# A change to a kernel

A Trainium2 kernel in Tile. Each change is traced through the code before it is run; then its result is given, and at the end why.

## The inputs

From the reference program:

~~~python
kernel_name = 'mk_metaformer_d2_conv_nchw128_e9d46f'
~~~

The reference program's inputs, by name, type and shape:

~~~text
x: float32 [4, 128, 64, 64]
L0_conv_Wq: float32 [128, 128]
L0_conv_bq: float32 [128]
L0_conv_Wk: float32 [128, 128]
L0_conv_bk: float32 [128]
L0_conv_Wv: float32 [128, 128]
L0_conv_bv: float32 [128]
L0_conv_Wo: float32 [128, 128]
L0_conv_bo: float32 [128]
L0_conv_off_dw_w: float32 [32, 1, 7, 7]
L0_conv_off_dw_b: float32 [32]
L0_conv_ln_w: float32 [32]
L0_conv_ln_b: float32 [32]
L0_conv_off_pw_w: float32 [2, 32]
L0_conv_rpe_w: float32 [128, 1, 3, 3]
L0_conv_rpe_b: float32 [128]
L0_ffn_W: float32 [128, 128]
L0_ffn_V: float32 [128, 128]
L0_ffn_gamma: float32 [128]
L0_ffn_beta: float32 [128]
L1_conv_W_in: float32 [8, 128, 512]
L1_conv_conv_w: float32 [8, 256, 4]
L1_conv_conv_b: float32 [8, 256]
L1_conv_W_xproj: float32 [8, 256, 40]
L1_conv_W_dt: float32 [8, 8, 256]
L1_conv_b_dt: float32 [8, 256]
L1_conv_A_log: float32 [8, 256, 16]
L1_conv_D_skip: float32 [8, 256]
L1_conv_W_out: float32 [8, 256, 128]
L1_conv_rms_w: float32 [8, 128]
L1_ffn_gate_w: float32 [64, 128]
L1_ffn_gate_b: float32 [64]
L1_ffn_weight1: float32 [64, 129, 512]
L1_ffn_weight2: float32 [64, 513, 128]
~~~

## The kernel

This version passes the check below. Parts that the changes do not touch are left out, as marked.

~~~python
from contextlib import ExitStack
import concourse.bass as bass
import concourse.tile as tile
from concourse import mybir
from concourse._compat import with_exitstack
from concourse.masks import make_identity
F32 = mybir.dt.float32
AF = mybir.ActivationFunctionType
ALU = mybir.AluOpType
AX = mybir.AxisListType
EXP_LN = "natural_log_exp_and_others"
PSUM = bass.MemoryType.PSUM
DRAM = bass.MemoryType.DRAM
P = 128
B = 4
H = W = 64
L = H * W
G = 4
HD = P // G
K = 7
BLK = 512
ROWS = BLK // W
NBLK = L // BLK
TC = 16
KR, KC = ROWS + K - 1, TC + K - 1
NKEY = KR * KC
CH_ROWS = (5, 5, 4)
CHK = CH_ROWS[0] * KC
NPAD = len(CH_ROWS) * CHK
DEPTH = 8
NH = 2
DI = NH * P
# ... lines 33 to 42 stand in the diff
RT = 128
V_BQ, V_BK, V_BV, V_BO, V_DWB, V_LNW, V_LNB, V_RPEB, V_GAMMA, V_BETA, V_GATEB, V_N = range(12)
class Ops:
    def __init__(self, nc, const):
        self.nc = nc
        self.ident = const.tile([P, P], F32, name="ident")
        make_identity(nc, self.ident)
        self.avg = const.tile([P, P], F32, name="avg")
        nc.vector.memset(self.avg, 1.0 / P)
        self.one = const.tile([P, 1], F32, name="one")
        nc.vector.memset(self.one, 1.0)
        self.eps5 = const.tile([P, 1], F32, name="eps5")
        nc.vector.memset(self.eps5, 1e-5)
        self.eps6 = const.tile([P, 1], F32, name="eps6")
        nc.vector.memset(self.eps6, 1e-6)
    def rstd(self, out, var, eps):
        self.nc.scalar.activation(out, var, AF.Ln, bias=eps)
        self.nc.scalar.activation(out, out, AF.Exp, scale=-0.5)
    def norm(self, out, x, n, avg, eps, work, psum, tag="mm"):
        nc = self.nc
        mean = psum.tile([P, n], F32, tag=tag, name="mean")
        nc.tensor.matmul(mean, avg, x, start=True, stop=True)
        xm = work.tile([P, n], F32, tag="xm", name="xm")
        nc.vector.tensor_tensor(xm, x, mean, ALU.subtract)
        sq = work.tile([P, n], F32, tag="sq", name="sq")
        nc.gpsimd.tensor_tensor(sq, xm, xm, ALU.mult)
        var = psum.tile([P, n], F32, tag=tag, name="var")
        nc.tensor.matmul(var, avg, sq, start=True, stop=True)
        r = work.tile([P, n], F32, tag="rstd", name="rstd")
        self.rstd(r, var, eps)
        shape = list(out.shape)
        if len(shape) == 3:
            xm = xm.rearrange("p (a b) -> p a b", a=shape[1])
            r = r.rearrange("p (a b) -> p a b", a=shape[1])
        nc.gpsimd.tensor_tensor(out, xm, r, ALU.mult)
def rows(ap, a=ROWS):
    return ap.rearrange("p (a b) -> p a b", a=a)
def conv_layer(tc, ops, I, x1_d, wx_d, stats):
    nc = tc.nc
    with ExitStack() as ctx:
        c = ctx.enter_context(tc.tile_pool(name="l0c", bufs=1))
        big = ctx.enter_context(tc.tile_pool(name="l0big", bufs=1))
        w = ctx.enter_context(tc.tile_pool(name="l0w", bufs=2))
        ps = ctx.enter_context(tc.tile_pool(name="l0ps", bufs=3, space=PSUM))
        ps_l = ctx.enter_context(tc.tile_pool(name="l0psl", bufs=2, space=PSUM))
        ps_t = ctx.enter_context(tc.tile_pool(name="l0pst", bufs=2, space=PSUM))
        ps_a = ctx.enter_context(tc.tile_pool(name="l0psa", bufs=1, space=PSUM))
        vec = c.tile([P, V_N], F32, name="vec")
        nc.sync.dma_start(out=vec, in_=I["vec"])
        proj = c.tile([P, 5, P], F32, name="proj")
        nc.sync.dma_start(out=proj, in_=I["proj"])
        wq, wk, wv, wo, wf = (proj[:, i, :] for i in range(5))
        dww = c.tile([P, K * K], F32, name="dww")
        nc.sync.dma_start(out=dww, in_=I["dw"])
        rpe = c.tile([P, 9], F32, name="rpe")
        nc.sync.dma_start(out=rpe, in_=I["rpe"])
        offw = c.tile([P, 2, P], F32, name="offw")
        nc.sync.dma_start(out=offw, in_=I["offw"])
        mask = c.tile([P, 9, NKEY], F32, name="mask")
        nc.sync.dma_start(out=mask, in_=I["mask"])
# ... lines 103 to 109 left out
        for t in range(9):
            nc.vector.tensor_scalar(rwo[:, t, :], wo, rpe[:, t : t + 1], None, ALU.mult)
# ... lines 112 to 115 left out
        scale = HD**-0.5
        for b in range(B):
# ... lines 118 to 120 left out
            qp = big.tile([P, H + 6, W + 6], F32, tag="qp", name="qp", bufs=2)
# ... lines 122 to 128 left out
            for i in range(NBLK):
                r = i * ROWS
                xb = w.tile([P, BLK], F32, tag="xb", name="xb")
                nc.sync.dma_start(out=xb, in_=I["x"][:, b, i * BLK : (i + 1) * BLK])
                ops.norm(xn[:, r : r + ROWS, 0:W], xb, BLK, ops.avg, ops.eps6, w, ps)
                pq = ps.tile([P, BLK], F32, tag="mm", name="pq")
                nc.tensor.matmul(rows(pq), wq, xn[:, r : r + ROWS, 0:W], start=True, stop=True)
                nc.scalar.activation(
                    qp[:, r + 3 : r + 3 + ROWS, 3 : W + 3], rows(pq), AF.Identity, bias=col(V_BQ)
                )
                nc.vector.tensor_scalar(
# ... lines 140 to 143 left out
                    ALU.add,
                )
            for i in range(NBLK):
                r = i * ROWS
                acc = w.tile([P, BLK], F32, tag="acc", name="acc")
                nc.vector.tensor_scalar(
                    rows(acc), qp[:, r : r + ROWS, 0:W], dww[:, 0:1], col(V_DWB), ALU.mult, ALU.add
                )
                for t in range(1, K * K):
                    dy, dx = divmod(t, K)
                    nc.vector.scalar_tensor_tensor(
# ... lines 155 to 158 left out
                        ALU.mult,
                        ALU.add,
                    )
                on = w.tile([P, BLK], F32, tag="on", name="on")
                ops.norm(on, acc, BLK, gavg, ops.eps6, w, ps)
                nc.scalar.activation(on, on, AF.Gelu, bias=col(V_LNB), scale=col(V_LNW))
                frac = []
                for ax in range(2):
                    po = ps.tile([P, BLK], F32, tag="mm", name="po")
                    nc.tensor.matmul(po, offw[:, ax, :], on, start=True, stop=True)
                    f = w.tile([P, BLK], F32, tag=f"frac{ax}", name="f")
                    nc.scalar.activation(f, po, AF.Tanh)
                    nc.gpsimd.tensor_scalar(f, f, 0.5, 0.5, ALU.mult, ALU.add)
# ... lines 172 to 174 left out
                for dy, eng in ((0, nc.gpsimd), (1, nc.vector)):
# ... lines 176 to 178 left out
                    eng.tensor_tensor(rows(t), right, left, ALU.subtract)
                    eng.tensor_tensor(rows(t), rows(t), fx, ALU.mult)
                    eng.tensor_tensor(rows(t), rows(t), left, ALU.add)
# ... lines 182 to 192 left out
            for i in range(NBLK):
# ... lines 194 to 196 left out
                for j in range(W // TC):
# ... lines 198 to 211 left out
                    last = CH_ROWS[2] * KC
# ... lines 213 to 216 left out
                    for g in range(G):
# ... lines 218 to 226 left out
                        lg = w.tile([P, NKEY], F32, tag="lg", name="lg")
                        nc.vector.tensor_tensor(lg, pl, mask[:, m, :], ALU.add)
                        nc.vector.tensor_reduce(
                            top[:, g : g + 1], lg, AX.X, ALU.max, negate=True
                        )
                        nc.gpsimd.tensor_scalar(
                            top[:, g : g + 1], top[:, g : g + 1], scale, None, ALU.mult
# ... lines 234 to 236 left out
                        nc.scalar.activation(
                            ex[:, 0:NKEY],
                            lg,
                            AF.Exp,
                            bias=top[:, g : g + 1],
                            scale=scale,
                            accum_out=tot[:, g : g + 1],
                        )
                        pt = ps_t.tile([P, 3, P], F32, tag="tr", name="pt")
                        for n in range(3):
                            nc.tensor.transpose(
                                pt[:CHK, n, :], ex[:, n * CHK : (n + 1) * CHK], ops.ident
                            )
                        at = w.tile([P, 3, P], F32, tag="at", name="at")
                        nc.scalar.copy(at[:CHK], pt[:CHK])
                        for n, nr in enumerate(CH_ROWS):
                            nc.tensor.matmul(
                                pa[:, ch],
                                at[: nr * KC, n, :],
# ... lines 256 to 261 left out
                    nc.vector.tensor_tensor(
                        att.rearrange("p (g d) -> p g d", g=G),
                        pa.rearrange("p (g d) -> p g d", g=G),
                        tot.unsqueeze(2).to_broadcast([P, G, HD]),
                        ALU.mult,
                    )
                    pt = ps_t.tile([P, 3, P], F32, tag="tr", name="pt")
                    nc.tensor.transpose(pt[:, 0, :], att, ops.ident)
                    nc.vector.tensor_scalar(
                        sblk[:, :, j * TC : (j + 1) * TC],
                        pt[:, 0, :].rearrange("p (a b) -> p a b", a=ROWS),
                        col(V_RPEB),
                        None,
                        ALU.add,
                    )
                po = ps.tile([P, BLK], F32, tag="mm", name="po")
                nc.tensor.matmul(
                    po, wo, sblk.rearrange("p a b -> p (a b)"), start=True, stop=False
                )
                for t in range(9):
                    dy, dx = divmod(t, 3)
                    nc.tensor.matmul(
                        rows(po),
# ... lines 285 to 289 left out
                here = (slice(None), b, slice(i * BLK, (i + 1) * BLK))
                xr = w.tile([P, BLK], F32, tag="xb", name="xr")
                nc.sync.dma_start(out=xr, in_=I["x"][here])
                x1 = w.tile([P, BLK], F32, tag="x1", name="x1")
                nc.vector.scalar_tensor_tensor(x1, po, col(V_BO), xr, ALU.add, ALU.add)
                nc.sync.dma_start(out=x1_d[here], in_=x1)
                tn = w.tile([P, BLK], F32, tag="on", name="tn")
                ops.norm(tn, x1, BLK, ops.avg, ops.eps5, w, ps)
                pw = ps.tile([P, BLK], F32, tag="mm", name="pw")
                nc.tensor.matmul(pw, wf, tn, start=True, stop=True)
                wx = w.tile([P, BLK], F32, tag="wx", name="wx")
                nc.scalar.copy(wx, pw)
                nc.vector.bn_stats(stats[:, b * NBLK + i, :], wx)
                nc.sync.dma_start(out=wx_d[here], in_=wx)
def recurrence(tc, ops, I, stats, wx_d, x1_d, x2_d):
    nc = tc.nc
    with ExitStack() as ctx:
        c = ctx.enter_context(tc.tile_pool(name="rc", bufs=1))
        w = ctx.enter_context(tc.tile_pool(name="rw", bufs=3))
        ps = ctx.enter_context(tc.tile_pool(name="rps", bufs=2, space=PSUM))
        vt = c.tile([P, P], F32, name="vt")
        nc.sync.dma_start(out=vt, in_=I["V"])
        vec = c.tile([P, V_N], F32, name="vec")
        nc.sync.dma_start(out=vec, in_=I["vec"])
        mv = c.tile([P, 2], F32, name="mv")
        nc.vector.bn_aggr(mv, stats.rearrange("p n s -> p (n s)"))
        sc = c.tile([P, 1], F32, name="sc")
        ops.rstd(sc, mv[:, 1:2], ops.eps5)
        nc.vector.tensor_tensor(sc, sc, vec[:, V_GAMMA : V_GAMMA + 1], ALU.mult)
        sh = c.tile([P, 1], F32, name="sh")
        nc.vector.tensor_tensor(sh, mv[:, 0:1], sc, ALU.mult)
        nc.vector.tensor_tensor(sh, vec[:, V_BETA : V_BETA + 1], sh, ALU.subtract)
        y0 = c.tile([P, B], F32, name="y0")
        nc.vector.memset(y0, 0.0)
        before = y0
        for n in range(L // RT):
            here = (slice(None), slice(None), slice(n * RT, (n + 1) * RT))
            wx = w.tile([P, B, RT], F32, tag="wx", name="wx")
            nc.sync.dma_start(out=wx, in_=wx_d[here])
            x1 = w.tile([P, B, RT], F32, tag="x1", name="x1")
            nc.sync.dma_start(out=x1, in_=x1_d[here])
            nc.vector.tensor_scalar(wx, wx, sc, sh, ALU.mult, ALU.add)
            p = ps.tile([P, RT, B], F32, tag="p", name="p")
            nc.tensor.matmul(
                p, ops.ident, wx.rearrange("p b t -> p t b"), start=True, stop=False,
                skip_group_check=True,
            )
            y = w.tile([P, RT, B], F32, tag="y", name="y")
            for t in range(RT):
                nc.tensor.matmul(
                    p[:, t, :], vt, before, start=False, stop=True, skip_group_check=True
                )
                nc.scalar.activation(y[:, t, :], p[:, t, :], AF.Sigmoid)
                before = y[:, t, :]
            nc.gpsimd.tensor_tensor(x1, x1, y.rearrange("p t b -> p b t"), ALU.add)
            nc.sync.dma_start(out=x2_d[here], in_=x1)
W_CONV, W_D, W_MADE = 0, DC * DI, DC * DI + NH * P
W_Z, W_X, W_DT, W_OUT, W_GIVEN = 0, DI, DI + NH * P, 2 * DI + NH * P, 2 * DI + 2 * NH * P
def mamba_weights(tc, ops, I, made_d):
    nc = tc.nc
    with tc.tile_pool(name="mw", bufs=2) as w:
        skip = w.tile([P, DEPTH, NH], F32, name="skip", bufs=1)
        nc.sync.dma_start(out=skip, in_=I["m_skip"])
        for l in range(DEPTH):
            wi = w.tile([P, DI], F32, tag="wi", name="wi")
            nc.sync.dma_start(out=wi, in_=I["m_in"][l])
            taps = w.tile([P, DC, DI], F32, tag="taps", name="taps")
            nc.sync.dma_start(out=taps, in_=I["m_taps"][l].partition_broadcast(P))
            made = w.tile([P, W_MADE], F32, tag="made", name="made")
            for t in range(DC):
                nc.gpsimd.tensor_tensor(
                    made[:, W_CONV + t * DI : W_CONV + (t + 1) * DI], wi, taps[:, t, :], ALU.mult
                )
            for h in range(NH):
                nc.vector.tensor_scalar(
                    made[:, W_D + h * P : W_D + (h + 1) * P],
                    ops.ident,
                    skip[:, l, h : h + 1],
                    None,
# ... lines 369 to 386 stand in the diff
        nc.sync.dma_start(out=bdt, in_=I["m_bdt"])
        rmsw = c.tile([P, DEPTH], F32, name="rmsw")
        nc.sync.dma_start(out=rmsw, in_=I["m_rms"])
        A = c.tile([P, DEPTH, NH, NS], F32, name="A")
# ... lines 391 to 557 stand in the diff
    with ExitStack() as ctx:
        c = ctx.enter_context(tc.tile_pool(name="ec", bufs=1))
        big = ctx.enter_context(tc.tile_pool(name="eb", bufs=1))
        w = ctx.enter_context(tc.tile_pool(name="ew", bufs=2))
        wt = ctx.enter_context(tc.tile_pool(name="ewt", bufs=4))
        ps = ctx.enter_context(tc.tile_pool(name="eps", bufs=4, space=PSUM))
        ps_t = ctx.enter_context(tc.tile_pool(name="epst", bufs=2, space=PSUM))
        gate = c.tile([P, 2, P], F32, name="gate")
        nc.sync.dma_start(out=gate, in_=I["gate"])
        vec = c.tile([P, V_N], F32, name="vec")
        nc.sync.dma_start(out=vec, in_=I["vec"])
        b1 = c.tile([P, NHC, E], F32, name="b1")
        nc.sync.dma_start(out=b1, in_=I["b1"])
        b2 = c.tile([P, E], F32, name="b2")
        nc.sync.dma_start(out=b2, in_=I["b2"])
        pooled = c.tile([P, E, B], F32, name="pooled")
        picks = [big.tile([P, L], F32, name=f"pick{i}") for i in range(B // 2)]
        for pr in range(B // 2):
            lg = big.tile([P, L], F32, tag="lg", name="lg")
            tok = [big.tile([P, NT, P], F32, tag=f"tok{i}", name="tok") for i in range(2)]
            for i in range(NBLK):
                pg = ps.tile([P, BLK], F32, tag="pg", name="pg", bufs=2)
                for k in range(2):
                    x3 = w.tile([P, BLK], F32, tag="x3", name="x3")
                    nc.sync.dma_start(
                        out=x3, in_=x3_d[:, 2 * pr + k, i * BLK : (i + 1) * BLK]
                    )
                    t = w.tile([P, BLK], F32, tag="t", name="t")
                    ops.norm(t, x3, BLK, ops.avg, ops.eps5, w, ps, tag="mm")
                    nc.tensor.matmul(pg, gate[:, k, :], t, start=k == 0, stop=k == 1)
                    pt = ps_t.tile([P, 4, P], F32, tag="pt", name="pt")
                    for n in range(4):
                        nc.tensor.transpose(pt[:, n, :], t[:, n * P : (n + 1) * P], ops.ident)
                    nc.scalar.copy(tok[k][:, 4 * i : 4 * i + 4, :], pt)
                nc.vector.tensor_scalar(
                    lg[:, i * BLK : (i + 1) * BLK], pg, vec[:, V_GATEB : V_GATEB + 1], None, ALU.add
                )
            top = w.tile([P, 8], F32, tag="top", name="top")
            nc.vector.max(out=top, in_=lg)
            neg = w.tile([P, 1], F32, tag="neg", name="neg")
            nc.vector.tensor_scalar(neg, top[:, 0:1], -1.0, None, ALU.mult)
            tot = w.tile([P, 1], F32, tag="tot", name="tot")
            nc.scalar.activation(lg, lg, AF.Exp, bias=neg, accum_out=tot)
            nc.vector.reciprocal(tot, tot)
            nc.vector.tensor_scalar(lg, lg, tot, None, ALU.mult)
            best = w.tile([P, 8], F32, tag="best", name="best")
            nc.vector.max(out=best, in_=lg)
            rest = big.tile([P, L], F32, tag="rest", name="rest")
            nc.vector.match_replace(out=rest, in_to_replace=best, in_values=lg, imm_value=0.0)
            nc.gpsimd.tensor_tensor(picks[pr], lg, rest, ALU.subtract)
            pk = big.tile([P, NT, P], F32, tag="pk", name="pk")
            for q in range(NT // 4):
                pt = ps_t.tile([P, 4, P], F32, tag="pt", name="pt")
                for n in range(4):
                    o = (4 * q + n) * P
                    nc.tensor.transpose(pt[:, n, :], picks[pr][:, o : o + P], ops.ident)
                nc.scalar.copy(pk[:, 4 * q : 4 * q + 4, :], pt)
            for k in range(2):
                pp = ps.tile([P, E], F32, tag="mm", name="pp")
# ... lines 617 to 622 left out
        ohT = c.tile([P, B, E], F32, name="ohT")
        NE = 16
        for q in range(E // NE):
            ph = ps.tile([P, NE, NHC, B], F32, tag="mm", name="ph")
            for n in range(NE):
                e = q * NE + n
                w1 = wt.tile([P, HID], F32, tag="w1", name="w1")
                nc.sync.dma_start(out=w1, in_=I["w1"][e, 0:P, :])
                for k in range(NHC):
                    nc.tensor.matmul(
                        ph[:, n, k, :], w1[:, k * P : (k + 1) * P], pooled[:, e, :],
                        start=True, stop=True,
                    )
            hid = w.tile([P, NE, NHC, B], F32, tag="hid", name="hid")
            for k in range(NHC):
                nc.vector.tensor_tensor(
                    hid[:, :, k, :],
                    ph[:, :, k, :],
                    b1[:, k, q * NE : (q + 1) * NE].unsqueeze(2).to_broadcast([P, NE, B]),
                    ALU.add,
                )
            nc.scalar.activation(hid, hid, AF.Gelu)
            po = ps.tile([P, NE, B], F32, tag="mm", name="po")
            for n in range(NE):
                e = q * NE + n
                w2 = wt.tile([P, NHC, P], F32, tag="w2", name="w2")
                nc.sync.dma_start(
                    out=w2, in_=I["w2"][e, 0:HID, :].rearrange("(k p) o -> p k o", p=P)
                )
                for k in range(NHC):
                    nc.tensor.matmul(
                        po[:, n, :], w2[:, k, :], hid[:, n, k, :],
                        start=k == 0, stop=k == NHC - 1,
                    )
            for b in range(B):
                nc.vector.tensor_tensor(
                    ohT[:, b, q * NE : (q + 1) * NE], po[:, :, b], b2[:, q * NE : (q + 1) * NE],
                    ALU.add,
                )
        for pr in range(B // 2):
            pt = ps_t.tile([P, 4, P], F32, tag="pt", name="pt")
            nc.tensor.transpose(
                pt[:, 0, :], ohT[:, 2 * pr : 2 * pr + 2, :].rearrange("p b e -> p (b e)"), ops.ident
            )
            for k in range(2):
                b = 2 * pr + k
                oh = w.tile([P, P], F32, tag="oh", name="oh")
                nc.vector.memset(oh, 0.0)
                nc.vector.tensor_copy(oh[k * E : (k + 1) * E, :], pt[k * E : (k + 1) * E, 0, :])
                for i in range(NBLK):
                    here = (slice(None), b, slice(i * BLK, (i + 1) * BLK))
                    po = ps.tile([P, BLK], F32, tag="mm", name="po")
                    nc.tensor.matmul(
                        po, oh, picks[pr][:, i * BLK : (i + 1) * BLK], start=True, stop=True
                    )
                    x3 = w.tile([P, BLK], F32, tag="x3", name="x3")
                    nc.sync.dma_start(out=x3, in_=x3_d[here])
                    nc.vector.tensor_tensor(x3, x3, po, ALU.add)
                    nc.sync.dma_start(out=out[here], in_=x3)
@with_exitstack
def tile_kernel(ctx: ExitStack, tc: tile.TileContext, I, out):
    nc = tc.nc
    const = ctx.enter_context(tc.tile_pool(name="const", bufs=1))
    dram = ctx.enter_context(tc.tile_pool(name="scratch", bufs=1, space=DRAM))
    nc.scalar.preload_act_table_set(EXP_LN)
    ops = Ops(nc, const)
    stats = const.tile([P, B * NBLK, 6], F32, name="stats")
    x1_d = dram.tile([P, B, L], F32, name="x1_d")
    x2_d = dram.tile([P, B, L], F32, name="x2_d")
    x3_d = dram.tile([P, B, L], F32, name="x3_d")
    wx_d = dram.tile([P, B, L], F32, name="wx_d")
    made_d = dram.tile([DEPTH, P, W_MADE], F32, name="made_d")
# ... lines 695 to 701 stand in the diff
    def seen(first, count, window, size):
        start = min(max(first - K // 2, 0), size - window)
        q = np.arange(first, first + count)
        k = np.arange(start, start + window)
        lo = np.clip(q - K // 2, 0, size - K)[:, None]
        return (k[None] >= lo) & (k[None] < lo + K)
    r = [seen(f, ROWS, KR, H) for f in (0, ROWS, H - ROWS)]
    c = [seen(f, TC, KC, W) for f in (0, TC, W - TC)]
    m = np.stack([np.einsum("ak,bl->abkl", x, y).reshape(P, NKEY) for x in r for y in c], axis=1)
    return np.where(m, np.float32(0), np.float32(-1e30)).astype(np.float32)
def layouts(a):
    import numpy as np
    def halves(v):
        return np.moveaxis(v.reshape(DEPTH, NH, P, *v.shape[2:]), 2, 0)
    f = {k: np.asarray(v) for k, v in a.items()}
    o = {}
    o["x"] = f["x"].reshape(B, P, L).transpose(1, 0, 2)
    o["proj"] = np.stack(
        [f[n].T for n in ("L0_conv_Wq", "L0_conv_Wk", "L0_conv_Wv", "L0_conv_Wo", "L0_ffn_W")],
        axis=1,
    )
    o["V"] = f["L0_ffn_V"].T
    vec = [f[f"L0_conv_b{n}"] for n in "qkvo"]
    vec += [np.tile(f[f"L0_conv_{n}"], G) for n in ("off_dw_b", "ln_w", "ln_b")]
    vec += [f["L0_conv_rpe_b"], f["L0_ffn_gamma"], f["L0_ffn_beta"], np.tile(f["L1_ffn_gate_b"], 2)]
    o["vec"] = np.stack(vec, axis=1)
    o["dw"] = np.tile(f["L0_conv_off_dw_w"].reshape(HD, K * K), (G, 1))
    o["rpe"] = f["L0_conv_rpe_w"].reshape(P, 9)
    offw = np.zeros((P, 2, P), np.float32)
    for g in range(G):
        ch = slice(g * HD, (g + 1) * HD)
# ... lines 733 to 736 left out
    o["m_in"] = w_in[:, :, :DI]
    o["m_taps"] = f["L1_conv_conv_w"].transpose(0, 2, 1)
    given = np.zeros((DEPTH, P, W_GIVEN), np.float32)
    given[:, :, W_Z : W_Z + DI] = w_in[:, :, DI:]
    for h in range(NH):
        ch = slice(h * P, (h + 1) * P)
        given[:, :, W_X + h * P : W_X + h * P + RK + 2 * NS] = f["L1_conv_W_xproj"][:, ch]
        given[:, :, W_OUT + h * P : W_OUT + (h + 1) * P] = f["L1_conv_W_out"][:, ch]
    given[:, :RK, W_DT : W_DT + DI] = f["L1_conv_W_dt"]
    o["m_given"] = given
# ... lines 747 to 751 left out
    gate = np.zeros((P, 2, P), np.float32)
    gate[:, 0, :E] = f["L1_ffn_gate_w"].T
    gate[:, 1, E:] = f["L1_ffn_gate_w"].T
    o["gate"] = gate
    o["w1"] = f["L1_ffn_weight1"]
# ... lines 757 to 760 left out
def kernel(**inputs):
# ... lines 762 to 764 left out
    arrays, I = {}, {}
    for name, a in layouts(inputs).items():
        arrays[f"in_{name}_dram"] = a
        I[name] = nc.dram_tensor(f"in_{name}_dram", a.shape, F32, kind="ExternalInput").ap()
    out = nc.dram_tensor("out_dram", (P, B, L), F32, kind="ExternalOutput").ap()
    with tile.TileContext(nc) as tc:
        tile_kernel(tc, I, out)
    r = run_bass_kernel_spmd(nc, [arrays], core_ids=[0])
    return r.results[0]["out_dram"].transpose(1, 0, 2).reshape(B, P, H, W)
~~~

## The check

Each version is built for the chip and then run in the instruction-level simulator with its race detector on. The run must end, and the outputs must be finite and agree with the reference within bounds. A version can fail by a data race, a semaphore race, a deadlock, NaN or inf, wrong values, a read of memory that it has not written, or a refusal by the build. The simulator fills memory that was never written with NaN and refuses most reads of bytes that still belong to an earlier tile. Tile gives a tile its slot at its first write; tiles of one tag take their slots in the order in which the code first writes them, while other ready work may be reordered; a deadlock over slots is found when the kernel is built.

## Change 1, to the kernel above

~~~diff
--- before.py
+++ after.py
@@ -33,10 +33,8 @@
 NS = 16
 RK = 8
 DC = 4
-TL = 256
+TL = 512
 NCK = L // TL
-SG = 8
-NSG = NS // SG
 E = 64
 HID = 512
 NHC = HID // P
@@ -369,18 +367,28 @@
                     ALU.mult,
                 )
             nc.sync.dma_start(out=made_d[l], in_=made)
+class Body:
+    def __init__(self, ck, l, b):
+        self.ck, self.l, self.b = ck, l, b
+        self.Cb = {}
 def mamba(tc, ops, I, made_d, x2_d, x3_d):
     nc = tc.nc
+    NSLOT = NS // 2 * NH
+    NB = TL // P
+    HQ = TL // 2
     with ExitStack() as ctx:
         c = ctx.enter_context(tc.tile_pool(name="mc", bufs=1))
         wp = ctx.enter_context(tc.tile_pool(name="mwp", bufs=2))
+        w1 = ctx.enter_context(tc.tile_pool(name="mw1", bufs=1))
         w = ctx.enter_context(tc.tile_pool(name="mwk", bufs=2))
-        bc = ctx.enter_context(tc.tile_pool(name="mbc", bufs=2))
-        sc = ctx.enter_context(tc.tile_pool(name="msc", bufs=3))
-        up = ctx.enter_context(tc.tile_pool(name="mu", bufs=7))
+        dap = ctx.enter_context(tc.tile_pool(name="mda", bufs=4))
+        hsp = ctx.enter_context(tc.tile_pool(name="mhs", bufs=5))
+        cbp = ctx.enter_context(tc.tile_pool(name="mcb", bufs=9))
+        up = ctx.enter_context(tc.tile_pool(name="mu", bufs=6))
         dr = ctx.enter_context(tc.tile_pool(name="mdr", bufs=4, space=DRAM))
-        ps = ctx.enter_context(tc.tile_pool(name="mps", bufs=1, space=PSUM))
-        ps2 = ctx.enter_context(tc.tile_pool(name="mps2", bufs=2, space=PSUM))
+        psf = ctx.enter_context(tc.tile_pool(name="mpf", bufs=2, space=PSUM))
+        psx = ctx.enter_context(tc.tile_pool(name="mpx", bufs=2, space=PSUM))
+        psy = ctx.enter_context(tc.tile_pool(name="mpy", bufs=1, space=PSUM))
         cb = c.tile([P, DEPTH, NH], F32, name="cb")
         nc.sync.dma_start(out=cb, in_=I["m_cb"])
         bdt = c.tile([P, DEPTH, NH], F32, name="bdt")
@@ -391,167 +399,355 @@
         nc.sync.dma_start(out=A, in_=I["m_A"])
         nc.scalar.activation(A, A, AF.Exp)
         nc.vector.tensor_scalar(A, A, -1.0, None, ALU.mult)
+        i64 = c.tile([P, 64], F32, name="i64")
+        nc.vector.tensor_tensor(i64, ops.ident[:, 0:64], ops.ident[:, 64:P], ALU.add)
         tail = c.tile([P, DEPTH, B, DC - 1], F32, name="tail")
         nc.vector.memset(tail, 0.0)
         state = c.tile([P, DEPTH, B, NH, NS], F32, name="state")
         nc.vector.memset(state, 0.0)
-        decays = [c.tile([P, SG, TL + 1], F32, name=f"decay{i}") for i in range(3)]
-        for d in decays:
-            nc.vector.memset(d[:, :, 0:1], 0.0)
-        n_dec = 0
         T0 = DC - 1
         us = {}
         weights = {}
-        def start(ck, b):
-            x2 = w.tile([P, TL], F32, tag="x2", name="x2")
-            nc.sync.dma_start(out=x2, in_=x2_d[:, b, ck * TL : (ck + 1) * TL])
-            us[b] = up.tile([P, T0 + TL], F32, tag="u", name="u")
-            ops.norm(us[b][:, T0:], x2, TL, ops.avg, ops.eps6, w, ps2, tag="o")
+        def bank():
+            return psf.tile([P, TL], F32, tag="f", name="f")
+        def blocks(ap):
+            return ap.rearrange("p (q b t) -> p b q t", q=2, b=NB)
         def load(l):
             made = wp.tile([P, W_MADE], F32, tag="made", name="made")
             nc.sync.dma_start(out=made, in_=made_d[l])
             given = wp.tile([P, W_GIVEN], F32, tag="given", name="given")
             nc.sync.dma_start(out=given, in_=I["m_given"][l])
             weights[l] = made, given
-        def front(l, b):
-            made, given = weights[l]
-            u = us[b]
-            nc.gpsimd.tensor_copy(u[:, 0:T0], tail[:, l, b, :])
-            nc.gpsimd.tensor_copy(tail[:, l, b, :], u[:, TL : TL + T0])
-            px = ps.tile([P, NH, TL], F32, tag="px", name="px")
-            pz = ps.tile([P, NH, TL], F32, tag="pz", name="pz")
-            xc = w.tile([P, NH, TL], F32, tag="xc", name="xc")
+        def start_a(o):
+            o.x2 = w1.tile([P, TL], F32, tag="x2", name="x2")
+            nc.sync.dma_start(out=o.x2, in_=x2_d[:, o.b, o.ck * TL : (o.ck + 1) * TL])
+        def start_b(o):
+            mean = bank()
+            nc.tensor.matmul(mean, ops.avg, o.x2, start=True, stop=True)
+            o.xm = w1.tile([P, TL], F32, tag="xm", name="xm")
+            nc.vector.tensor_tensor(o.xm, o.x2, mean, ALU.subtract)
+        def start_c(o):
+            sq = w1.tile([P, TL], F32, tag="sq", name="sq")
+            nc.scalar.activation(sq, o.xm, AF.Square)
+            o.var = bank()
+            nc.tensor.matmul(o.var, ops.avg, sq, start=True, stop=True)
+            rstd(o.var, ops.eps6)
+        def start_d(o):
+            us[o.b] = up.tile([P, T0 + TL], F32, tag="u", name="u")
+            nc.vector.tensor_tensor(us[o.b][:, T0:], o.xm, o.var, ALU.mult)
+        def rstd(v, eps):
+            r = w1.tile([P, TL], F32, tag="r", name="r")
+            nc.scalar.activation(r, v, AF.Ln, bias=eps)
+            nc.scalar.activation(v, r, AF.Exp, scale=-0.5)
+        def halo(o):
+            o.made, o.given = weights[o.l]
+            o.u = us[o.b]
+            nc.gpsimd.tensor_copy(o.u[:, 0:T0], tail[:, o.l, o.b, :])
+            nc.gpsimd.tensor_copy(tail[:, o.l, o.b, :], o.u[:, TL : TL + T0])
+            o.px = {}
+        def proj(o, h, t):
+            if t == 0:
+                o.px[h] = bank()
+            at = W_CONV + t * DI + h * P
+            nc.tensor.matmul(
+                o.px[h], o.made[:, at : at + P], o.u[:, t : t + TL], start=t == 0, stop=t == DC - 1
+            )
+        def silu(o):
+            o.xc = w.tile([P, NH, TL], F32, tag="xc", name="xc")
+            o.gate = w.tile([P, NH, TL], F32, tag="gate", name="gate")
             for h in range(NH):
-                for t in range(DC):
-                    o = W_CONV + t * DI + h * P
-                    nc.tensor.matmul(
-                        px[:, h, :], made[:, o : o + P], u[:, t : t + TL],
-                        start=t == 0, stop=t == DC - 1,
-                    )
+                nc.scalar.activation(
+                    o.xc[:, h, :], o.px[h], AF.Silu, bias=cb[:, o.l, h : h + 1]
+                )
             for h in range(NH):
-                o = W_Z + h * P
+                pz = bank()
+                at = W_Z + h * P
+                nc.tensor.matmul(pz, o.given[:, at : at + P], o.u[:, T0:], start=True, stop=True)
+                nc.scalar.activation(o.gate[:, h, :], pz, AF.Silu)
+            nc.scalar.preload_act_table_set(EXP_LN)
+        def xproj(o):
+            pd = bank()
+            for h in range(NH):
+                at = W_X + h * P
                 nc.tensor.matmul(
-                    pz[:, h, :], given[:, o : o + P], u[:, T0:], start=True, stop=True
-                )
+                    pd, o.given[:, at : at + P], o.xc[:, h, :], start=h == 0, stop=h == NH - 1
+                )
+            o.dbl = w1.tile([P, NB, 2, 64], F32, tag="dbl", name="dbl")
+            nc.scalar.copy(o.dbl, blocks(pd))
+            o.c_d = dr.tile([NS, TL], F32, tag="c_d", name="c_d")
+            nc.sync.dma_start(
+                out=o.c_d.rearrange("s (q n t) -> s n q t", n=NB, q=2),
+                in_=o.dbl[RK + NS : RK + 2 * NS],
+            )
+        def give_c(o, sp):
+            o.Cb[sp] = cbp.tile([P, 2, TL], F32, tag="Cb", name="Cb")
+            nc.sync.dma_start(
+                out=o.Cb[sp], in_=o.c_d[2 * sp : 2 * sp + 2].partition_broadcast(P)
+            )
+        def step_proj(o):
+            o.pt = {}
             for h in range(NH):
-                nc.scalar.activation(xc[:, h, :], px[:, h, :], AF.Silu, bias=cb[:, l, h : h + 1])
-            gate = w.tile([P, NH, TL], F32, tag="gate", name="gate")
-            silu = nc.scalar.activation(gate, pz, AF.Silu)
-            with tc.issue_after(silu.ins):
-                nc.scalar.preload_act_table_set(EXP_LN)
-            pd = ps.tile([P, TL], F32, tag="pd", name="pd")
+                o.pt[h] = bank()
+                at = W_DT + h * P
+                nc.tensor.matmul(
+                    blocks(o.pt[h]), o.given[:, at : at + P], o.dbl, start=True, stop=True
+                )
+        def softplus(o):
+            o.dt = w.tile([P, NH, TL], F32, tag="dt", name="dt")
+            e = w1.tile([P, NH, TL], F32, tag="yTs", name="e")
+            lg = w1.tile([P, NH, TL], F32, tag="dtx", name="lg")
             for h in range(NH):
-                o = W_X + h * P
-                nc.tensor.matmul(
-                    pd, given[:, o : o + P], xc[:, h, :], start=h == 0, stop=h == NH - 1
-                )
-            dbl = w.tile([P, TL], F32, tag="dbl", name="dbl")
-            nc.vector.tensor_copy(dbl, pd)
-            bc_d = dr.tile([2, NS, TL], F32, tag="bc_d", name="bc_d")
-            nc.sync.dma_start(out=bc_d.rearrange("a s t -> (a s) t"), in_=dbl[RK : RK + 2 * NS, :])
-            Bb = bc.tile([P, NS, TL], F32, tag="Bb", name="Bb")
-            nc.sync.dma_start(out=Bb, in_=bc_d[0].partition_broadcast(P))
-            Cb = bc.tile([P, NS, TL], F32, tag="Cb", name="Cb")
-            nc.sync.dma_start(out=Cb, in_=bc_d[1].partition_broadcast(P))
-            pt = ps.tile([P, NH, TL], F32, tag="pt", name="pt")
-            e = w.tile([P, NH, TL], F32, tag="e", name="e")
-            dt = w.tile([P, NH, TL], F32, tag="dt", name="dt")
-            for h in range(NH):
-                o = W_DT + h * P
-                nc.tensor.matmul(pt[:, h, :], given[:, o : o + P], dbl, start=True, stop=True)
-            for h in range(NH):
-                nc.scalar.activation(e[:, h, :], pt[:, h, :], AF.Abs, bias=bdt[:, l, h : h + 1])
+                nc.scalar.activation(e[:, h, :], o.pt[h], AF.Abs, bias=bdt[:, o.l, h : h + 1])
                 nc.vector.tensor_scalar(
-                    dt[:, h, :], pt[:, h, :], bdt[:, l, h : h + 1], 0.0, ALU.add, ALU.max
+                    o.dt[:, h, :], o.pt[h], bdt[:, o.l, h : h + 1], 0.0, ALU.add, ALU.max
                 )
             nc.scalar.activation(e, e, AF.Exp, scale=-1.0)
-            lg = w.tile([P, NH, TL], F32, tag="lg", name="lg")
             nc.scalar.activation(lg, e, AF.Ln, bias=ops.one)
-            nc.gpsimd.tensor_tensor(dt, dt, lg, ALU.add)
+            nc.gpsimd.tensor_tensor(o.dt, o.dt, lg, ALU.add)
             nc.vector.tensor_scalar(lg, e, 1.0, 1.0, ALU.add, ALU.subtract)
             nc.gpsimd.tensor_tensor(e, e, lg, ALU.subtract)
-            nc.gpsimd.tensor_tensor(dt, dt, e, ALU.add)
-            dtx = w.tile([P, NH, TL], F32, tag="dtx", name="dtx")
-            nc.vector.tensor_tensor(dtx, dt, xc, ALU.mult)
-            return made, given, xc, gate, Bb, Cb, dt, dtx
-        def back(l, b, made, given, xc, gate, Bb, Cb, dt, dtx):
-            nonlocal n_dec
-            y = w.tile([P, NH, TL], F32, tag="y", name="y")
+            nc.gpsimd.tensor_tensor(o.dt, o.dt, e, ALU.add)
+        def step_x(o):
+            o.dtx = w1.tile([P, NH, TL], F32, tag="dtx", name="dtx")
             for h in range(NH):
-                py = ps2.tile([P, TL], F32, tag="py", name="py")
+                to = o.dtx[:, h, :].rearrange("p (n q t) -> p n q t", n=NB, q=2)
+                nc.gpsimd.tensor_tensor(
+                    to, blocks(o.dt[:, h, :]), blocks(o.xc[:, h, :]), ALU.mult
+                )
+        def turn(o, h):
+            if h == 0:
+                o.dtxT = w.tile([P, NH, NB, P], F32, tag="dtxT", name="dtxT")
+            p = bank()
+            for n in range(NB):
+                nc.tensor.transpose(
+                    p[:, n * P : (n + 1) * P],
+                    o.dtx[:, h, n * P : (n + 1) * P],
+                    ops.ident,
+                )
+            nc.scalar.copy(o.dtxT[:, h].rearrange("p n d -> p (n d)"), p)
+        def turn_b(o):
+            o.BT = bank()
+            for n in range(NB):
+                nc.tensor.transpose(
+                    o.BT[:, n * P : (n + 1) * P],
+                    o.dbl[:, n].rearrange("p q t -> p (q t)"),
+                    ops.ident,
+                )
+        def diag(o, n):
+            if n == 0:
+                o.diag = w.tile([P, NB, NS // 2, 64, 2], F32, tag="diag", name="diag")
+            for k in range(2):
+                at = n * P + RK + k
+                nc.vector.tensor_tensor(
+                    o.diag[:, n, :, :, k],
+                    o.BT[:, at : at + NS : 2].unsqueeze(2).to_broadcast([P, NS // 2, 64]),
+                    i64.unsqueeze(1).to_broadcast([P, NS // 2, 64]),
+                    ALU.mult,
+                )
+        def decay(o, j):
+            sp, h = divmod(j, NH)
+            if j == 0:
+                o.dA = {}
+            o.dA[j] = dap.tile([P, 2, TL], F32, tag="dA", name="dA")
+            for k in range(2):
+                s = 2 * sp + k
+                nc.scalar.activation(
+                    o.dA[j][:, k, :], o.dt[:, h, :], AF.Exp, scale=A[:, o.l, h, s : s + 1]
+                )
+        def inputs(o, j):
+            sp, h = divmod(j, NH)
+            if j == 0:
+                o.dBx = {}
+            o.dBx[j] = psx.tile([P, TL, 2], F32, tag="dBx", name="dBx")
+            for n in range(NB):
+                for q in range(2):
+                    at = q * HQ + n * 64
+                    row = slice(q * 64, (q + 1) * 64)
+                    nc.tensor.matmul(
+                        o.dBx[j][:, at : at + 64, :],
+                        o.dtxT[row, h, n, :],
+                        o.diag[row, n, sp],
+                        start=True,
+                        stop=True,
+                    )
+        def scan(o, j):
+            sp, h = divmod(j, NH)
+            if j == 0:
+                o.hs = {}
+            hs = o.hs[j] = hsp.tile([P, 2, TL], F32, tag="hs", name="hs")
+            for k in range(2):
+                s = 2 * sp + k
+                nc.vector.tensor_tensor_scan(
+                    hs[:, k, :],
+                    o.dA[j][:, k, :],
+                    o.dBx[j][:, :, k],
+                    state[:, o.l, o.b, h, s : s + 1],
+                    ALU.mult,
+                    ALU.add,
+                )
+        def times_c(o, j):
+            sp, h = divmod(j, NH)
+            hs = o.hs[j]
+            nc.gpsimd.tensor_copy(
+                state[:, o.l, o.b, h, 2 * sp : 2 * sp + 2].unsqueeze(2), hs[:, :, TL - 1 : TL]
+            )
+            nc.gpsimd.tensor_tensor(hs, hs, o.Cb[sp], ALU.mult)
+        def skips(o):
+            o.yT = psy.tile([P, NH, NB, P], F32, tag="yT", name="yT")
+            for h in range(NH):
+                at = W_D + h * P
+                for n in range(NB):
+                    nc.tensor.matmul(
+                        o.yT[:, h, n, :],
+                        o.xc[:, h, n * P : (n + 1) * P],
+                        o.made[:, at : at + P],
+                        start=n == 0,
+                        stop=True,
+                        skip_group_check=True,
+                    )
+        def add_up(o, j):
+            h = j % NH
+            for k in range(2):
+                for n in range(NB):
+                    nc.tensor.matmul(
+                        o.yT[:, h, n, :],
+                        o.hs[j][:, k, n * P : (n + 1) * P],
+                        ops.ident,
+                        start=False,
+                        stop=True,
+                        is_transpose=True,
+                        skip_group_check=True,
+                    )
+        def leave(o):
+            o.yTs = w1.tile([P, NH, TL], F32, tag="yTs", name="yTs")
+            for h in range(NH):
+                nc.scalar.copy(o.yTs[:, h, :], o.yT[:, h].rearrange("p n d -> p (n d)"))
+            o.y = w1.tile([P, NH, TL], F32, tag="y", name="y")
+        def turn_back(o, h):
+            p = bank()
+            for n in range(NB):
+                nc.tensor.transpose(p[:, n * P : (n + 1) * P], o.yTs[:, h, n * P : (n + 1) * P], ops.ident)
+            nc.vector.tensor_tensor(o.y[:, h, :], p, o.gate[:, h, :], ALU.mult)
+        def out_proj(o):
+            po = bank()
+            for h in range(NH):
+                at = W_OUT + h * P
                 nc.tensor.matmul(
-                    py, made[:, W_D + h * P : W_D + (h + 1) * P], xc[:, h, :],
-                    start=True, stop=False,
-                )
-                for sg in range(NSG):
-                    ss = slice(sg * SG, (sg + 1) * SG)
-                    dA = decays[n_dec % len(decays)]
-                    n_dec += 1
-                    for s in range(SG):
-                        n = sg * SG + s
-                        nc.scalar.activation(
-                            dA[:, s, 1:], dt[:, h, :], AF.Exp, scale=A[:, l, h, n : n + 1]
-                        )
-                    hs = sc.tile([P, SG, TL + 1], F32, tag="hs", name="hs")
-                    nc.vector.tensor_copy(hs[:, :, 0:1], state[:, l, b, h, ss].unsqueeze(2))
-                    nc.vector.tensor_tensor(
-                        hs[:, :, 1:],
-                        dtx[:, h : h + 1, :].to_broadcast([P, SG, TL]),
-                        Bb[:, ss, :],
-                        ALU.mult,
-                    )
-                    flat = hs.rearrange("p s t -> p (s t)")
-                    nc.vector.tensor_tensor_scan(
-                        flat, dA.rearrange("p s t -> p (s t)"), flat, 0.0, ALU.mult, ALU.add
-                    )
-                    nc.vector.tensor_copy(
-                        state[:, l, b, h, ss].unsqueeze(2), hs[:, :, TL : TL + 1]
-                    )
-                    nc.gpsimd.tensor_tensor(hs[:, :, 1:], hs[:, :, 1:], Cb[:, ss, :], ALU.mult)
-                    for s in range(SG):
-                        nc.tensor.matmul(
-                            py, ops.ident, hs[:, s, 1:], start=False,
-                            stop=sg == NSG - 1 and s == SG - 1,
-                        )
-                nc.vector.tensor_tensor(y[:, h, :], py, gate[:, h, :], ALU.mult)
-            po = ps2.tile([P, TL], F32, tag="o", name="po")
-            for h in range(NH):
-                o = W_OUT + h * P
-                nc.tensor.matmul(
-                    po, given[:, o : o + P], y[:, h, :], start=h == 0, stop=h == NH - 1
-                )
-            sq = w.tile([P, TL], F32, tag="sq", name="sq")
-            nc.scalar.activation(sq, po, AF.Square)
-            pm = ps2.tile([P, TL], F32, tag="o", name="pm")
-            nc.tensor.matmul(pm, ops.avg, sq, start=True, stop=True)
-            r = w.tile([P, TL], F32, tag="rstd", name="r")
-            ops.rstd(r, pm, ops.eps5)
-            us[b] = up.tile([P, T0 + TL], F32, tag="u", name="u")
-            nc.vector.scalar_tensor_tensor(
-                us[b][:, T0:], po, rmsw[:, l : l + 1], r, ALU.mult, ALU.mult
-            )
-        def end(ck, b):
-            here = (slice(None), b, slice(ck * TL, (ck + 1) * TL))
-            x3 = w.tile([P, TL], F32, tag="x3", name="x3")
+                    po, o.given[:, at : at + P], o.y[:, h, :], start=h == 0, stop=h == NH - 1
+                )
+            o.sq = w1.tile([P, TL], F32, tag="sq", name="sq")
+            nc.scalar.activation(o.sq, po, AF.Square)
+            o.pos = w1.tile([P, TL], F32, tag="pos", name="pos")
+            nc.scalar.activation(o.pos, po, AF.Copy, scale=rmsw[:, o.l : o.l + 1])
+        def rms(o):
+            o.pm = bank()
+            nc.tensor.matmul(o.pm, ops.avg, o.sq, start=True, stop=True)
+            rstd(o.pm, ops.eps5)
+        def rms_u(o):
+            us[o.b] = up.tile([P, T0 + TL], F32, tag="u", name="u")
+            nc.vector.tensor_tensor(us[o.b][:, T0:], o.pos, o.pm, ALU.mult)
+        def end(o):
+            here = (slice(None), o.b, slice(o.ck * TL, (o.ck + 1) * TL))
+            x3 = w1.tile([P, TL], F32, tag="x3", name="x3")
             nc.sync.dma_start(out=x3, in_=x2_d[here])
-            nc.gpsimd.tensor_tensor(x3, x3, us[b][:, T0:], ALU.add)
+            nc.gpsimd.tensor_tensor(x3, x3, us[o.b][:, T0:], ALU.add)
             nc.sync.dma_start(out=x3_d[here], in_=x3)
-        bodies = [(ck, l, b) for ck in range(NCK) for l in range(DEPTH) for b in range(B)]
-        before = None
-        for body in [*bodies, None]:
-            if body is not None:
-                ck, l, b = body
-                if b == 0:
-                    load(l)
-                if l == 0:
-                    start(ck, b)
-                ahead = front(l, b)
-            if before is not None:
-                (ck, l, b), made = before
-                back(l, b, *made)
-                if l == DEPTH - 1:
-                    end(ck, b)
-            before = body, ahead
+        bodies = [Body(ck, l, b) for ck in range(NCK) for l in range(DEPTH) for b in range(B)]
+        def get(i):
+            return bodies[i] if 0 <= i < len(bodies) else None
+        def front(n, j):
+            if j == 0:
+                halo(n)
+            if j in (0, 1):
+                proj(n, 0, 2 * j)
+                proj(n, 0, 2 * j + 1)
+            elif j in (3, 4):
+                proj(n, 1, 2 * (j - 3))
+                proj(n, 1, 2 * (j - 3) + 1)
+            elif j == 5:
+                silu(n)
+            elif j == 6:
+                xproj(n)
+            elif j == 8:
+                step_proj(n)
+            elif j == 9:
+                softplus(n)
+            elif j == 10:
+                turn_b(n)
+                step_x(n)
+            elif j == 12:
+                turn(n, 0)
+            elif j == 13:
+                turn(n, 1)
+            if 11 <= j <= 12:
+                diag(n, 2 * (j - 11))
+                diag(n, 2 * (j - 11) + 1)
+            if 8 <= j:
+                give_c(n, j - 8)
+        def last(q, j):
+            if j == 1:
+                leave(q)
+            elif j == 6:
+                turn_back(q, 0)
+            elif j == 7:
+                turn_back(q, 1)
+            elif j == 9:
+                out_proj(q)
+            elif j == 11:
+                rms(q)
+            elif j == 13:
+                rms_u(q)
+            elif j == 14 and q.l == DEPTH - 1:
+                end(q)
+        def begin(s, j):
+            if j == 8:
+                start_a(s)
+            elif j == 13:
+                start_b(s)
+            elif j == 14:
+                start_c(s)
+            elif j == 15:
+                start_d(s)
+        load(0)
+        for s in bodies[0:2]:
+            for j in range(NSLOT):
+                begin(s, j)
+        for j in range(NSLOT):
+            front(bodies[0], j)
+        decay(bodies[0], 0)
+        decay(bodies[0], 1)
+        inputs(bodies[0], 0)
+        for i in range(len(bodies) + 1):
+            o, n, q, s = get(i), get(i + 1), get(i - 1), get(i + 2)
+            if o is not None and o.b == 1 and i + 3 < len(bodies):
+                load((o.l + 1) % DEPTH)
+            for j in range(NSLOT):
+                if o is not None:
+                    if j + 2 < NSLOT:
+                        decay(o, j + 2)
+                    elif n is not None:
+                        decay(n, j + 2 - NSLOT)
+                    if j + 1 < NSLOT:
+                        inputs(o, j + 1)
+                    elif n is not None:
+                        inputs(n, 0)
+                    scan(o, j)
+                    times_c(o, j)
+                    if j == 2:
+                        skips(o)
+                    elif j == 3:
+                        add_up(o, 0)
+                        add_up(o, 1)
+                    elif j > 3:
+                        add_up(o, j - 2)
+                if q is not None and j < 2:
+                    add_up(q, NSLOT - 2 + j)
+                if q is not None:
+                    last(q, j)
+                if n is not None:
+                    front(n, j)
+                if s is not None and s.l == 0:
+                    begin(s, j)
 def experts(tc, ops, I, x3_d, out):
     nc = tc.nc
     NT = L // P
@@ -695,7 +891,8 @@
     mamba_weights(tc, ops, I, made_d)
     conv_layer(tc, ops, I, x1_d, wx_d, stats)
     recurrence(tc, ops, I, stats, wx_d, x1_d, x2_d)
-    mamba(tc, ops, I, made_d, x2_d, x3_d)
+    with tc.manual_schedule():
+        mamba(tc, ops, I, made_d, x2_d, x3_d)
     experts(tc, ops, I, x3_d, out)
 def attention_masks():
     import numpy as np
~~~

### Trace

1. The hunks, in order:
   - Constants: `TL = 512`, so NCK = 8; SG and NSG go.
   - `Body` is a record of per-body tiles.
   - Pools: new `w1` (1), `dap` (4), `hsp` (5), `cbp` (9), `up` 7 to 6. PSUM pools become `psf` (2), `psx` (2), `psy` (1).
   - The decay tiles go and `i64` comes.
   - `start`/`front`/`back` split into small stages. `bank()` gives tag `f`, [P, 512].
   - B enters through transposed `dtxT` times `diag` on the PE. The scan is per state. y is summed transposed in `yT`.
   - Issue becomes a hand-made table of 16 slots (`NSLOT = 16 // 2 * 2`).
   - The call is wrapped in `with tc.manual_schedule():`.

2. PSUM space. `f`: 512 × 4 = 2048 B, one bank × 2 = 2. `dBx`: 4096 B, two banks × 2 = 4. `yT`: 2 × 4 × 128 × 4 = 4096 B, 2 banks. The sum is 8 of 8. It fits, with no spare bank, so every short-lived product shares the two slots of `f`.

3. SBUF space per partition.
   - made 2 × 5120 and given 2 × 4096 give 18432.
   - `w1`: x2, xm, sq, r, dbl, pos, x3 at 2048 and yTs, dtx, y at 4096 give 26624.
   - `w`: xc, gate, dt, dtxT at 4096 and diag at 16384, twice, give 65536.
   - dA 16384, hs 20480, Cb 36864, u about 6 × 2080 = 12480.
   - `mc` about 5920, const about 1900.
   - The total is about 204600 against about 208 KiB. It fits.

4. Token order. `blocks` reads token q·256 + n·64 + t as (n, q, t). `dbl` is stored [n, q, t], and `c_d` is written through `"s (q n t) -> s n q t"`, so DRAM is back in time order. C is rows RK+NS to RK+2NS = 24..39, matching a given block of RK + 2·NS columns. `step_proj` writes `blocks(o.pt[h])`, natural order again. These agree.

5. Do the K = 64 matmuls of `inputs` collide? q=0 uses partitions 0..63, q=1 uses 64..127, which are different row tiles. The Trainium skill's PSUM page forbids different row tiles in one bank at once. `at = q * HQ + n * 64` times 2 floats gives 0..511 for q=0 and 512..1023 for q=1, so each row tile has its own bank. The columns are disjoint and each matmul is a whole sum by itself (`start=True`, `stop=True`), so each `start=True` clears bits that no sum needs. `diag[(q t), n, s, t', k]` is B times `i64`, 1 where p mod 64 = t', and `BT` column n·128 + 8 + s holds B. The product gives dtx·B at its token.

6. `yT`: `skips` uses `start=n == 0`, and each h is one whole bank, so n = 1..3 find clear bits and overwrite. `add_up` then adds fp32 transposes with `start=False`. The PSUM page's "never accumulates" concerns 1- and 2-byte transposes; for fp32 that sentence does not apply. `leave(q)` at j=1 follows `add_up(q, 15)` at j=1 and precedes `skips(o)` at j=2, so the single `yT` slot is handed over in order.

7. Operands: `tensor_tensor_scan` reads dA from SBUF and dBx from PSUM, one PSUM tensor. `rms_u` has `o.pos` in SBUF and `o.pm` in PSUM. GpSimd operations touch only SBUF. ScalarE writes fp32 back into `v` in PSUM, which is allowed. No refusal is visible.

8. Other rings. hs: at slot j, hs[j] is new and hs[j-2] is read by `add_up`; three to four live of five. dA: three live of four. Cb: at j=8 the new Cb is the ninth, and Cb[0..3] of o are past use. `e` (tag yTs) is written at j=9, after `turn_back` reads at j=6, 7. `lg` at j=9 precedes `dtx` at j=10. These close.

9. Ring `f`, slot by slot, for i=1, where o, n and q all exist. Order within a slot is `last(q, j)`, then `front(n, j)`.
   - j=0: px[0]. j=3: px[1]. Both held until `silu` at j=5. No other `bank()` falls in 1..4.
   - j=5: pz twice, after both px reads have been issued.
   - j=6: `turn_back(q, 0)`, then pd. j=7: `turn_back(q, 1)`.
   - j=8: `step_proj` takes pt[0] and pt[1], both slots. Their only readers are the Abs and tensor_scalar lines of `softplus`, at j=9.
   - j=9: `last(q, 9)` runs `out_proj(q)` first, with `po = bank()`. Only then does `front(n, 9)` run `softplus(n)`.

10. Does `po` wait for something behind it? The PE matmul into `po` needs pt[0] released. That needs `nc.scalar.activation(e[:, h, :], o.pt[h], AF.Abs, ...)`. In traced order ScalarE has `nc.scalar.activation(o.sq, po, AF.Square)` and the Copy into `o.pos` before that Abs. Square needs the `po` matmul. So: po matmul → slot of pt[0] → Abs → behind Square on ScalarE → po matmul. The skill states that the ScalarE queue is strict FIFO, so the cycle is real if traced order is kept.

11. Could reordering rescue it? The ordinary scheduler could take the ready Abs first. The body now stands inside `tc.manual_schedule()`, whose name and use with a hand-placed slot table indicate that written order is kept. Its definition is not printed, and this remains the uncertain link.

12. Is the same true elsewhere? At j=12 `turn(n, 0)` needs a slot while BT (read by `diag` later in j=12) and pm (read at j=13) are held. The PE waits for VectorE, and `diag` depends on nothing behind that transpose, so with per-engine order this only stalls. If order is kept across all engines, it would be a second block. At j=13 `rms_u` comes before `turn(n, 1)`. At i=0, q is None, so the cycle of step 10 first arises at i=1.

13. Weighing: arithmetic, banks, spaces and other rings close. The two slots of `f`, both held by pt[0] and pt[1] across `out_proj`, form a PE/ScalarE cycle in the written order, independent of timing. The forecast is a deadlock over slots, found when the kernel is built; a pass would need `manual_schedule` to let Abs overtake Square.

Verdict before the run: it deadlocks (chance of passing: 14 in 100).

### Result

The version deadlocked.

~~~text
DeadlockException: Deadlock detected!
Tile gate_24845 (needed by I-24850, InstActivation from kernel.py::466) is waiting for a slot of tag 'gate' (without tag= or offset=, a tile's tag is its name) of pool 'mwk' (bufs=2); all of that tag's slots are held by gate_24069, gate_24320.
Tile f_24880 (needed by I-24881, InstMatmult from kernel.py::629) is waiting for a slot of tag 'f' (without tag= or offset=, a tile's tag is its name) of pool 'mpf' (bufs=2); all of that tag's slots are held by f_24848, f_24851.
If the tiles on a line above must be live at the same time, raise bufs= for their tag or give some of them another tag.
  line 967, in kernel: with tile.TileContext(nc) as tc:
~~~

## Trying a fix

The first line is a ring the trace did not walk: `gate`, two slots. `silu(n)` writes a third gate at j=5, but q's gate is read only by `turn_back(q, 0)` and `turn_back(q, 1)` at j=6 and 7, while o's is live too. The second line closes the circle: f_24848 and f_24851 are the two `pz` banks, the first held for blocked I-24850, and f_24880 is the bank of `turn_back(q, 0)`. The `elif j == 6` line sets it off. The same slip stands at j=9 (step 10): `po` needs a `pt` bank whose Abs stands behind Square. A repair must read q's gate before j=5 and issue `out_proj` before j=8. Moving these stages costs no SBUF, unlike a third gate.

~~~diff
--- before.py
+++ after.py
@@ -688,9 +688,8 @@
             if j == 1:
                 leave(q)
-            elif j == 6:
+            elif j == 2:
                 turn_back(q, 0)
+                turn_back(q, 1)
             elif j == 7:
-                turn_back(q, 1)
-            elif j == 9:
                 out_proj(q)
             elif j == 11:
~~~

At j=2 only `px[0]` holds a bank of `f`, so both turns pass through the other before `px[1]` at j=3, and q's gate is free before j=5. At j=7 `po` takes a freed `pz` bank, and Square and Copy free it before `pt`. At j=12 `turn(n, 0)` waits only for VectorE's `diag`; the message shows PE and ScalarE stopped separately, so that should clear. No space is added. Values never reached by a run remain the main risk. Chance of passing: 80 in 100.

The patched version was refused by the build.

~~~text
ValueError: Unable to balance aps with more than 3 dims for APs c_d_24084 and dbl_24082 with shapes [16, 4, 2, 64] and [16, 8, 1, 64]; aps [[512, 16], [64, 4], [256, 2], [1, 64]] and [[512, 16], [64, 8], [1, 1], [1, 64]]
  Generated at kernel.py:478
  line 966, in kernel: with tile.TileContext(nc) as tc:
~~~

### A second try, on top of the first

Both slot waits are gone; the first cause held, and the build now reaches a fault the deadlock hid. The message names the C store in `xproj`. Its destination, the `"s (q n t) -> s n q t"` view of `c_d`, walks [512, 16], [64, 4], [256, 2], [1, 64]. Because n steps 64 and q steps 256, nothing merges, and four dims remain. The `dbl` side is contiguous past the partition and folds to 8 runs of 64, but the destination's four dims are past the limit of 3. The change's new block order set this off. A repair can keep time order in `c_d` with at most three dims a side: one store per q, each [16, 4, 64], does so. No other printed DMA of `mamba` permutes blocks.

~~~diff
--- before.py
+++ after.py
@@ -476,8 +476,9 @@
             nc.scalar.copy(o.dbl, blocks(pd))
             o.c_d = dr.tile([NS, TL], F32, tag="c_d", name="c_d")
-            nc.sync.dma_start(
-                out=o.c_d.rearrange("s (q n t) -> s n q t", n=NB, q=2),
-                in_=o.dbl[RK + NS : RK + 2 * NS],
-            )
+            for q in range(2):
+                nc.sync.dma_start(
+                    out=o.c_d[:, q * HQ : (q + 1) * HQ].rearrange("s (n t) -> s n t", n=NB),
+                    in_=o.dbl[RK + NS : RK + 2 * NS, :, q, :],
+                )
         def give_c(o, sp):
             o.Cb[sp] = cbp.tile([P, 2, TL], F32, tag="Cb", name="Cb")
~~~

For each q the destination is [512, 16], [64, 4], [1, 64] and the source [512, 16], [128, 4], [1, 64], so both sides hold three dims. The halves 0..255 and 256..511 are disjoint and together fill each row of `c_d`, and Tile makes the C loads wait for both stores. Compute operands have at most three dims past the partition. What remains is an unseen refusal or wrong values in `yT`'s transposed sums, neither yet reached by a run. Chance of passing: 82 in 100.

The patched version passed the check.

The pass confirms the two stores, one per q, and that the moved stages build together, but no run tested `turn_back` or `out_proj` alone; the patched version was not run on a chip. It cures both faults. "A repair must read q's gate before j=5 and issue `out_proj` before j=8" is too strong: a third gate also breaks the first cycle, and `softplus(n)` before `out_proj(q)` at j=9 also breaks the second.

## Why change 1 failed

The deciding rule is in the first message: a tile cannot be written while all slots of its tag are held. Tiles of tag `f` are first written in code order, so the bank of `turn_back(q, 0)` comes after the `pz` pair whatever `manual_schedule` does. In the passing kernel `front` of the new body runs before `back` of the one before, so only two gates live at once.

The second rule is the DMA builder's: both sides must balance to at most three dims. Before the change one contiguous block of rows went out with no blocks permuted.

On a chip. The build stops while the instructions are being ordered, so no program exists and nothing reaches a chip.

The trace in hindsight. The outcome was forecast from another cycle: step 10 blames `po` at j=9, while the message names `gate` and `f` in a circle met earlier, at j=5 and j=6 of the same i=1.

Step 13 is false where it says that "other rings close": three gates are live at j=5 and the ring has 2. Step 8 omits `gate`, and step 9 names the `pz` pair without the gate slot that its readers need.

Step 7's "No refusal is visible" looked at compute operands only. The store that step 4 rightly found to keep time order was refused for its dims.

Step 10's cycle follows from the written order, but no run showed it by itself; the patched version lacks it, with `out_proj(q)` before `step_proj(n)`. In the first message two engines stand blocked, which suggests that order is kept per engine. The patched version still has `turn(n, 0)` before the last `diag` calls with pm held, and it passed, so step 12's second block does not arise.

To carry over. When a kernel is cut into hand-ordered stages over several bodies, count for every tag the bodies whose tile is live at its first write, and check whether the last reader of the oldest tile itself needs a slot held by that write's inputs. Count also the dims of each DMA whose view permutes blocks, after merging the steps that can merge.
